# A change to a kernel

A Trainium2 kernel in Tile. Each change is traced through the code before it is run; then its result is given, and at the end why.

## The inputs

The reference program's inputs, by name, type and shape:

~~~text
x: float32 [16, 192, 64, 64]
L0_conv_m0: float32 [192, 3, 1]
L0_conv_m1: float32 [192, 3, 3]
L0_conv_m2: float32 [192, 3, 3]
L0_conv_m3: float32 [192, 1, 3]
L0_conv_b0: float32 [192, 3, 1]
L0_conv_b1: float32 [192, 3, 1]
L0_conv_b2: float32 [192, 3, 1]
L0_conv_b3: float32 [192, 1, 1]
L0_conv_f0: float32 [192, 3, 1]
L0_conv_f1: float32 [192, 3, 1]
L0_conv_f2: float32 [192, 3, 1]
L1_conv_W: float32 [192, 960]
L1_conv_b: float32 [192]
L2_conv_x_proj_weight: float32 [4, 38, 192]
L2_conv_dt_projs_weight: float32 [4, 192, 6]
L2_conv_dt_projs_bias: float32 [4, 192]
L2_conv_A_logs: float32 [768, 16]
L2_conv_Ds: float32 [768]
L3_conv_w3: float32 [192, 1, 3, 3]
L3_conv_w5: float32 [192, 1, 5, 5]
L3_conv_wh: float32 [192, 1, 1, 7]
L3_conv_wv: float32 [192, 1, 7, 1]
L3_conv_pw: float32 [192, 192]
L3_conv_gamma: float32 [192]
L3_conv_beta: float32 [192]
~~~

## The kernel

This version passes the check below. Parts that the changes do not touch are left out, as marked.

~~~python
from contextlib import ExitStack
import numpy as np
import concourse.bass as bass
import concourse.tile as tile
from concourse import mybir
from concourse.bass import ds
from concourse.masks import make_identity
from concourse._compat import with_exitstack
F32 = mybir.dt.float32
BF16 = mybir.dt.bfloat16
AF = mybir.ActivationFunctionType
ALU = mybir.AluOpType
AX = mybir.AxisListType
PSUM = bass.MemoryType.PSUM
DRAM = bass.MemoryType.DRAM
P = 128
C = 192
NT = 3
HW = 64
L = HW * HW
BLOCKS = [(0, 0), (1, 0), (0, 1), (1, 1), (2, 1), (1, 2), (2, 2)]
INTO = [[(n, ji) for n, (ji, jo) in enumerate(BLOCKS) if jo == j] for j in range(NT)]
NG = 6
GR = 96
K, N, R = 4, 16, 6
LC = 1024
NC_ = L // LC
ORDER = (1, 3, 0, 2)
RD = 2 * R
# ... lines 30 to 33 left out
    def __init__(self, tc, engine):
        self._tc, self._engine = tc, engine
# ... lines 36 to 40 left out
class _Engines:
    def __init__(self, tc, in_order):
        nc = tc.nc
        of = (lambda e: _InOrder(tc, e)) if in_order else (lambda e: e)
        self.pe, self.act, self.dve = of(nc.tensor), of(nc.scalar), of(nc.vector)
        self.gps, self.sp = of(nc.gpsimd), of(nc.sync)
        self._in_order, self._table = in_order, None
    def table(self, *names):
        if self._in_order and self._table not in names:
            self._table = names[0]
            self.act.preload_act_table_set(names[0])
TANH = "exp_and_others"
LN = "natural_log_exp_and_others"
SIGMOID = "sigmoid_and_others"
@with_exitstack
def conv_preact_kernel(ctx: ExitStack, tc: tile.TileContext, a: dict):
# ... lines 57 to 59 left out
    npair = x_in.shape[0]
    def row_tiles(ap):
        return ap.rearrange("(j p) l -> p j l", p=P)
    dram = ctx.enter_context(tc.tile_pool(name="dram", bufs=1, space=DRAM))
    x1_d = dram.tile([NT * P, L], F32, name="x1_d")
    x3_d = dram.tile([npair, NT * P, L], F32, name="x3_d")
# ... lines 66 to 73 stand in the diff
    BP = 96
    pick = const.tile([BP, 2 * N], BF16, name="pick")
    pick_mix = const.tile([BP, N, 2, 64], BF16, name="pick_mix")
    for part in range(3):
        rows = slice(32 * part, 32 * part + 32)
        nc.vector.tensor_copy(pick[rows, :], ident[rows, rows])
# ... lines 80 to 84 left out
    def load(name, shape, pool=const):
        t = pool.tile(shape, F32, name="t_" + name, tag="t_" + name)
        nc.sync.dma_start(out=t, in_=a[name])
        return t
    grp = load("grp", [P, len(BLOCKS), P])
    dtw = load("dtw", [RD, K, NT, P])
# ... lines 91 to 94 left out
    wc = const.tile([P, NT, 7, 7], F32, name="wc")
    one_c = const.tile([P, 1], F32, name="one_c")
    minus_c = const.tile([P, 1], F32, name="minus_c")
# ... lines 98 to 107 stand in the diff
    def exp_and_ln():
        tc.keep_in_program_order(nc.scalar.preload_act_table_set("natural_log_exp_and_others"))
    def softplus(o, v, pool, shape, bias=0.0):
        rows = shape[0]
        e = pool.tile([P] + shape[1:], F32, name="sp_e", tag="sp_e")[:rows]
        w1 = pool.tile([P] + shape[1:], F32, name="sp_w", tag="sp_w")[:rows]
        ln = pool.tile([P] + shape[1:], F32, name="sp_l", tag="sp_l")[:rows]
        nc.scalar.activation(e, v, AF.Abs, bias=bias)
        nc.scalar.activation(o, v, AF.Relu, bias=bias)
        nc.scalar.activation(e, e, AF.Exp, scale=-1.0)
        nc.scalar.activation(ln, e, AF.Ln, bias=1.0)
        nc.vector.tensor_scalar(w1, e, 1.0, -1.0, ALU.add, ALU.add)
        nc.gpsimd.tensor_tensor(e, e, w1, ALU.subtract)
        nc.gpsimd.tensor_tensor(ln, ln, e, ALU.add)
        nc.gpsimd.tensor_tensor(o, o, ln, ALU.add)
    exp_and_ln()
    nc.scalar.activation(a_neg, a_neg, AF.Exp)
    nc.vector.tensor_scalar(a_neg, a_neg, -1.0, None, ALU.mult)
    with tc.tile_pool(name="prep", bufs=1) as prep, tc.tile_pool(
        name="prep_ps", bufs=2, space=PSUM
    ) as pps:
        m0 = load("m0", [P, 2 * NG, GR], prep)
        m12 = load("m12", [GR, 2, NG, GR], prep)
# ... lines 131 to 148 stand in the diff
            w12.rearrange("p i g m -> p (i g) m"),
            mask12.unsqueeze(1).to_broadcast([GR, 2 * NG, GR]),
            ALU.mult,
        )
        nc.vector.tensor_tensor(
# ... lines 154 to 181 stand in the diff
        w7x1 = load("w7x1", [P, NT, 7], prep)
        nc.vector.memset(wc, 0.0)
        nc.vector.tensor_copy(wc[:, :, 1:6, 1:6], w5x5)
# ... lines 185 to 188 left out
        ):
            nc.vector.tensor_tensor(part, part, w, ALU.add)
    class Made:
        def __init__(self, n):
            def d(name, shape, dtype=F32):
                return dram.tile(shape, dtype, name=f"{name}{n}")
            self.x2 = d("x2_d", [NT * P, L])
            self.b = d("b_d", [P, L])
            self.c = d("c_d", [P, L])
            self.dt = d("dt_d", [K * RD, L])
            self.bp = d("bp_d", [K, BP, L], BF16)
            self.cp = d("cp_d", [2 * 2 * N, L])
            self.gm = const.tile([P, NT], F32, name=f"gm{n}")
            self.rstd = const.tile([P, NT], F32, name=f"rstd{n}")
    sets = [Made(n) for n in range(2)]
    def image(ap):
        return ap.rearrange("p (h w) -> p h w", w=HW)
    def columns(ap):
        return ap.rearrange("p (h w) -> p w h", w=HW)
    def normalise(eng, o, v, gm, rstd, j):
        eng.tensor_scalar(o, v, gm[:, j : j + 1], rstd[:, j : j + 1], ALU.subtract, ALU.mult)
# ... lines 210 to 215 stand in the diff
        d2 = stat.tile([P, NT], F32, name="d2", tag="d2")
        half = stat.tile([P, NT], F32, name="half", tag="half")
        E.dve.memset(half, -0.5)
        for j in range(NT):
# ... lines 220 to 226 stand in the diff
                        s[:, jo : jo + 1],
                        grp[:, b, :],
                        src[:, ji : ji + 1],
                        start=(n == 0),
                        stop=(n == len(INTO[jo]) - 1),
                    )
                yield
            return s[:, :NT]
        s = yield from mean_of(mean)
        E.dve.tensor_scalar(gm, s, 1.0 / 6.0, None, ALU.mult)
        E.dve.tensor_tensor(d2, mean, gm, ALU.subtract)
        E.dve.tensor_tensor(d2, d2, d2, ALU.mult)
        E.dve.tensor_tensor(d2, d2, mv[:, :, 1], ALU.add)
        s = yield from mean_of(d2)
        E.dve.tensor_scalar(d2, s, 1.0 / 6.0, 1e-5, ALU.mult, ALU.add)
        E.gps.tensor_tensor(rstd, d2, half, ALU.pow)
    def front(i, o, E, ps, deep):
        with tc.tile_pool(name="f_st", bufs=1) as stat:
# ... lines 245 to 249 left out
                def load(u):
                    if u < 4 * NT:
                        j, c = divmod(u, 4)
                        got[u] = pool.tile([P, 1024], F32, name="f0x")
                        E.sp.dma_start(
                            out=got[u], in_=row_tiles(x_in[i])[:, j, 1024 * c : 1024 * c + 1024]
                        )
# ... lines 257 to 266 left out
            yield from group_norm(E, sts[0], stat, ps, gms[0], rstds[0])
            yield
            yield from layer0(i, E, ps, deep, sts[1], gms[0], rstds[0])
            yield from group_norm(E, sts[1], stat, ps, gms[1], rstds[1])
            yield
            yield from layer1(o, E, ps, deep, sts[2], gms[1], rstds[1])
            yield from group_norm(E, sts[2], stat, ps, o.gm, o.rstd)
            yield
            yield from project(o, E, ps)
            yield from split(o, E)
# ... lines 277 to 294 stand in the diff
                        j, c = divmod(ci, 8)
                        xs[ci] = xk.tile([P, 512], F32, name="l0_x", tag=f"l0_x{no}")
# ... lines 297 to 339 stand in the diff
                def advance():
# ... lines 341 to 408 stand in the diff
            name="l1r", bufs=6
        ) as rk:
            w1 = w_.tile([P, len(BLOCKS), 5, P], F32, name="w1s")
            E.sp.dma_start(out=w1, in_=a["w1"])
            xps, xrs, after = {}, {}, []
            def rows(c):
                return max(8 * c - 1, 0), min(8 * c + 9, HW)
            def load(c):
                if c < 8:
                    r0, r1 = rows(c)
                    xp = xps[c] = xk.tile([P, NT, 10, 66], F32, name="l1_xp")
                    E.gps.memset(xp[:, :, :, 0:1], 0.0)
                    E.gps.memset(xp[:, :, :, 65:66], 0.0)
                    if c == 0:
                        E.gps.memset(xp[:, :, 0, 1:65], 0.0)
                    if c == 7:
                        E.gps.memset(xp[:, :, 9, 1:65], 0.0)
                    for j in range(NT):
                        E.sp.dma_start(
                            out=xp[:, j, r0 - 8 * c + 1 : r1 - 8 * c + 1, 1:65],
                            in_=image(row_tiles(x1_d)[:, j, HW * r0 : HW * r1]),
                        )
# ... lines 431 to 437 left out
            def norm(c, j):
                if c < 8:
                    r0, r1 = rows(c)
                    v = xps[c][:, j, r0 - 8 * c + 1 : r1 - 8 * c + 1, 1:65]
                    normalise(E.gps, v, v, gm, rstd, j)
            def done(c, jo, p):
# ... lines 444 to 447 left out
                E.sp.dma_start(out=row_tiles(o.x2)[:, jo, 512 * c : 512 * c + 512], in_=x)
            def advance():
                for g in list(after):
                    if next(g, after) is after:
                        after.remove(g)
# ... lines 453 to 455 left out
            for j in range(NT):
                norm(0, j)
                yield
# ... lines 459 to 465 stand in the diff
                            E.pe.matmul(
                                p,
                                w1[:, b, s, :],
# ... lines 469 to 474 left out
                            if at == 4:
                                load(c + 1)
                            if at == 8:
# ... lines 478 to 484 stand in the diff
                yield
                advance()
            yield
    def project(o, E, ps):
        with tc.tile_pool(name="pjw", bufs=1) as w_, tc.tile_pool(name="pjx", bufs=2) as xk:
            less = w_.tile([P, NT], F32, name="less")
            E.dve.tensor_scalar(less, o.gm, -1.0, None, ALU.mult)
            proj = w_.tile([P, NT, 2 * P + K * RD], F32, name="projs")
            E.sp.dma_start(out=proj, in_=a["proj"])
            xns = {}
            def load(c):
                if c < 8:
                    xns[c] = xk.tile([P, NT, 512], F32, name="pj_x")
                    for j in range(NT):
                        E.sp.dma_start(
                            out=xns[c][:, j, :],
                            in_=row_tiles(o.x2)[:, j, 512 * c : 512 * c + 512],
                        )
            load(0)
            yield
            for c in range(8):
                load(c + 1)
# ... lines 507 to 520 stand in the diff
            yield
    def split(o, E):
        with tc.tile_pool(name="sp1", bufs=1) as one, tc.tile_pool(name="sp2", bufs=2) as two:
            nat = one.tile([P, L], F32, name="nat")
            E.sp.dma_start(out=nat[0:64, :], in_=o.b[0:64, :])
            E.sp.dma_start(out=nat[64:128, :], in_=o.c[0:64, :])
            bts = {}
            def load(m):
                if m < NC_:
                    bts[m] = two.tile([P, LC], F32, name="bt")
                    E.sp.dma_start(out=bts[m][64:128, :], in_=o.b[64:128, LC * m : LC * m + LC])
# ... lines 532 to 534 left out
            for m in range(NC_):
                load(m + 1)
                cs = slice(LC * m, LC * m + LC)
# ... lines 538 to 555 left out
    def scans(i, o, st3, nxt):
        E = _Engines(tc, True)
        with ExitStack() as es:
            def pool(name, bufs, **kw):
                return es.enter_context(tc.tile_pool(name=name, bufs=bufs, **kw))
            one = pool("l2one", 1)
            two = pool("l2two", 2)
            hp = pool("l2h", 6)
            cp = pool("l2c", 4)
# ... lines 565 to 571 stand in the diff
                for k in range(K):
                    for m in range(NC_):
# ... lines 574 to 580 stand in the diff
                return v[:, at // HW : (at + n) // HW, :]
            def load_bp(t):
                if t < T:
                    j, k, at, first = todo[t]
                    bps[t] = two.tile([BP, LC], BF16, name="bp")
                    E.sp.dma_start(out=bps[t], in_=o.bp[k, :, at : at + LC])
            def load_dt(t):
                if t < T:
                    j, k, at, first = todo[t]
                    dts[t] = two.tile([RD, LC], F32, name="dt")
                    src = o.dt[RD * k : RD * k + RD, :]
                    if k % 2 == 0:
                        E.sp.dma_start(out=dts[t], in_=src[:, at : at + LC])
                    else:
                        w0 = at // HW
# ... lines 596 to 606 left out
            def load_xc(t):
                if t < T and todo[t][1] == 0:
                    j, k, at, first = todo[t]
                    xcs[t] = two.tile([P, LC], F32, name="xc")
                    E.sp.dma_start(out=xcs[t], in_=row_tiles(o.x2)[:, j, at : at + LC])
            def skip_xc(t):
                if t < T and todo[t][1] == 0:
                    j, k, at, first = todo[t]
# ... lines 615 to 617 left out
            def load_c(s):
                t, n = divmod(s, N)
                j, k, at, first = todo[t]
                cb = cbs[s] = cp.tile([P, LC], F32, name="cb")
                src, row = (o.c, 64 + 16 * k) if k % 2 == 0 else (o.cp, 16 * (k - 1))
                for b, rows in {
                    0: ((0, slice(0, P)),),
                    1: ((0, slice(0, 64)), (1, slice(64, P))),
                    2: ((1, slice(0, P)),),
                }[j]:
                    r = row + N * b + n
                    E.sp.dma_start(
# ... lines 630 to 663 stand in the diff
                E.act.activation(w1, e, AF.Identity, bias=one_c)
                yield
                E.act.activation(w1, w1, AF.Identity, bias=minus_c)
                yield
                E.table(LN)
                E.act.activation(ln, e, AF.Ln, bias=1.0)
                yield
                E.gps.tensor_tensor(e, e, w1, ALU.subtract)
                yield
                E.gps.tensor_tensor(ln, ln, e, ALU.add)
                yield
                E.gps.tensor_tensor(delta, delta, ln, ALU.add)
                yield
# ... lines 677 to 683 stand in the diff
                dA = dAs[s] = two.tile([P, LC], F32, name="dA")
                E.table(TANH, LN)
                E.act.activation(dA, made[t][0], AF.Exp, scale=a_neg[:, k, j, n : n + 1])
            def spread(s):
                t, n = divmod(s, N)
                j, k, at, first = todo[t]
                pbt = pbs[s] = pb.tile([P, LC], F32, name="pbt")
# ... lines 691 to 695 left out
                for c in range(LC // 512):
                    cs = slice(512 * c, 512 * c + 512)
                    E.pe.matmul(pbt[:, cs], w, bps[t][:, cs], start=True, stop=True)
            def scan(s):
                t, n = divmod(s, N)
                j, k, at, first = todo[t]
                if (j, k) not in state:
                    state[j, k] = sp_.tile([P, N], F32, name="state")
# ... lines 704 to 714 left out
            def add_up(s):
# ... lines 716 to 719 left out
                    ysum[t] = py.tile([P, LC], F32, name="ysum")
# ... lines 721 to 728 left out
                for c in range(LC // 512):
                    cs = slice(512 * c, 512 * c + 512)
                    E.pe.matmul(ysum[t][:, cs], ident, h[:, cs], start=False, stop=(n == N - 1))
                if n == N - 1:
                    E.act.copy(seq(X, k, at, LC), image(ysum[t]))
            def finish(j):
                E.sp.dma_start(out=row_tiles(x3_d[i])[:, j, :], in_=X)
                for c in range(8):
                    E.dve.bn_stats(st3[:, j, c, :], X[:, 512 * c : 512 * c + 512])
                    yield
            load_xn(0)
            load_dt(0)
            load_bp(0)
            load_dt(1)
# ... lines 743 to 749 stand in the diff
                load_c(s)
                decay(s)
# ... lines 752 to 757 stand in the diff
                j, k, at, first = todo[t]
                if s + 2 < total:
                    load_c(s + 2)
# ... lines 761 to 763 left out
                if n == 4:
                    load_xc(t + 1)
                scan(s)
# ... lines 767 to 776 stand in the diff
                    load_xn(j + 1)
                if (t + 1) % (K * NC_) == 0 and n == 5:
                    norm_xn(j + 1)
                if n == 12:
# ... lines 781 to 794 stand in the diff
                for _ in g:
                    pass
    def layer3(i, st3):
        E = _Engines(tc, False)
        with tc.tile_pool(name="l3s", bufs=1) as stat, tc.tile_pool(name="l3x", bufs=1) as xk, tc.tile_pool(
            name="l3w", bufs=1
        ) as w_, tc.tile_pool(name="l3", bufs=2) as wk, tc.tile_pool(
            name="l3_pt", bufs=2, space=PSUM
        ) as pt, tc.tile_pool(name="l3_pz", bufs=4, space=PSUM) as pz:
            S = HW + 6
            xp = xk.tile([P, NT, S, S], F32, name="xp")
            inside = slice(3, 3 + HW)
            for j in range(NT):
                nc.sync.dma_start(
                    out=xp[:, j, inside, inside], in_=image(row_tiles(x3_d[i])[:, j, :])
                )
            pw = load("pw", [P, len(BLOCKS), P], w_)
            diag = w_.tile([P, NT, PE_TAPS, P], F32, name="diag")
            for edge in (slice(0, 3), slice(3 + HW, S)):
# ... lines 814 to 816 left out
            for j in range(NT):
                for t, (ty, tx) in enumerate(TAPS[:PE_TAPS]):
                    nc.gpsimd.tensor_scalar(
                        diag[:, j, t, :], ident, wc[:, j, ty, tx : tx + 1], None, ALU.mult
# ... lines 821 to 827 stand in the diff
                normalise(nc.vector, v, v, gm, rstd, j)
            zst = stat.tile([P, NT, 8, 6], F32, name="zst")
            for c in range(4):
                ys = []
                for j in range(NT):
                    ps = pt.tile([P, 1024], F32, name="l3_p")
                    for h in range(2):
                        for t, (ty, tx) in enumerate(TAPS[:PE_TAPS]):
                            r0 = 16 * c + 8 * h + ty
                            nc.tensor.matmul(
                                ps[:, 512 * h : 512 * h + 512],
# ... lines 839 to 844 left out
                    before = ps
# ... lines 846 to 857 left out
                for jo in range(NT):
                    z = wk.tile([P, 1024], F32, name="z")
                    for h in range(2):
                        ps = pz.tile([P, 512], F32, name="zp", tag="ps")
# ... lines 862 to 869 left out
                        nc.scalar.copy(z[:, 512 * h : 512 * h + 512], ps)
# ... lines 871 to 874 left out
            zmv = stat.tile([P, NT, 2], F32, name="zmv")
            for j in range(NT):
                nc.vector.bn_aggr(zmv[:, j, :], zst[:, j, :, :].rearrange("p c s -> p (c s)"))
            nc.sync.dma_start(out=zstat_d[i], in_=zmv.rearrange("p j s -> p (j s)"))
    def pair(i, q, more):
        with tc.tile_pool(name="st3", bufs=1) as p3:
# ... lines 881 to 888 stand in the diff
        with tc.For_i(0, looped, 2) as i:
            pair(i, 0, i + 1)
# ... lines 891 to 893 left out
    with tc.tile_pool(name="fin", bufs=1) as fin, tc.tile_pool(
        name="fin_ps", bufs=1, space=PSUM
    ) as fps:
        same = load("same", [P, NT, NT, P], fin)
# ... lines 898 to 906 left out
        scale = fin.tile([P, NT], F32, name="scale")
# ... lines 908 to 923 left out
        ps = over_images(zs[:, :, :, 0])
# ... lines 925 to 930 left out
        ps = over_images(dev)
# ... lines 932 to 936 left out
        with tc.tile_pool(name="last", bufs=2) as lp:
# ... lines 938 to 958 left out
def _groups(v):
    return np.ascontiguousarray(v.reshape(NG, 32, 3).transpose(2, 1, 0).reshape(GR, NG))
def _layout(v):
# ... lines 962 to 965 left out
    m0 = v["L0_conv_m0"].reshape(NG, 32, 3)
# ... lines 967 to 972 left out
    o["m12"] = np.zeros((GR, 2, NG, GR), f)
    o["mask12"] = np.zeros((GR, GR), f)
    for n, name in enumerate(("L0_conv_m1", "L0_conv_m2")):
# ... lines 976 to 981 left out
    o["m3"] = np.zeros((GR, NG, 32), f)
    m = v["L0_conv_m3"].reshape(NG, 32, 3)
# ... lines 984 to 990 stand in the diff
    w = v["L1_conv_W"].reshape(C, 5, C).transpose(2, 0, 1)
    o["w1"] = np.ascontiguousarray(_blocks(w).transpose(0, 1, 3, 2))
# ... lines 993 to 996 left out
    for b in range(2):
        of = slice(b * C, (b + 1) * C)
# ... lines 999 to 1020 left out
    same = (row[:, None] == row[None, :]).astype(f).reshape(NT, P, NT, P)
# ... lines 1022 to 1028 left out
    shape = arrays["in_x"].shape
# ... lines 1030 to 1040 left out
~~~

## The check

Each version is built for the chip and then run in the instruction-level simulator with its race detector on. The run must end, and the outputs must be finite and agree with the reference within bounds. A version can fail by a data race, a semaphore race, a deadlock, NaN or inf, wrong values, a read of memory that it has not written, or a refusal by the build. The simulator fills memory that was never written with NaN and refuses most reads of bytes that still belong to an earlier tile. Tile gives a tile its slot at its first write; tiles of one tag take their slots in the order in which the code first writes them, while other ready work may be reordered; a deadlock over slots is found when the kernel is built.

## Change 1, to the kernel above

~~~diff
--- before.py
+++ after.py
@@ -66,8 +66,8 @@
     z_d = dram.tile([npair, NT * P, L], F32, name="z_d")
     zstat_d = dram.tile([npair, P, NT * 2], F32, name="zstat_d")
     w0_d = dram.tile([P, 2 * NG, GR], F32, name="w0_d")
-    w12_d = dram.tile([GR, 2, NG, GR], F32, name="w12_d")
-    w3_d = dram.tile([GR, NG, 32], F32, name="w3_d")
+    wm_d = dram.tile([P, NG, 2 * GR + 32], F32, name="wm_d")
+    wt_d = dram.tile([GR, NG, GR + 64], F32, name="wt_d")
     const = ctx.enter_context(tc.tile_pool(name="const", bufs=1))
     ident = const.tile([P, P], F32, name="ident")
     make_identity(nc, ident)
@@ -98,10 +98,11 @@
     nc.vector.memset(one_c, 1.0)
     nc.vector.memset(minus_c, -1.0)
     tf = const.tile([GR, 3, NG], F32, name="tf")
-    bias0 = const.tile([GR, NG, 2], F32, name="bias0")
-    bias1 = const.tile([GR, NG, 2], F32, name="bias1")
-    bias2 = const.tile([GR, NG, 2], F32, name="bias2")
-    bias3 = const.tile([P, NT, 2], F32, name="bias3")
+    bias = const.tile([GR, 3, NG], F32, name="bias")
+    bias3 = const.tile([P, NT], F32, name="bias3")
+    side = const.tile([P, 2], F32, name="side")
+    nc.vector.memset(side[:, 0:1], -0.5)
+    nc.vector.memset(side[:, 1:2], 0.5)
     nc.vector.tensor_tensor(dsk[:, 0, :], dsk[:, 0, :], dsk[:, 1, :], ALU.add)
     nc.vector.tensor_tensor(dsk[:, 2, :], dsk[:, 2, :], dsk[:, 3, :], ALU.add)
     nc.vector.tensor_tensor(dsk[:, 0, :], dsk[:, 0, :], dsk[:, 2, :], ALU.add)
@@ -131,18 +132,15 @@
         m3 = load("m3", [GR, NG, 32], prep)
         mask0 = load("mask0", [P, 2 * NG, GR], prep)
         mask12 = load("mask12", [GR, GR], prep)
-        m0r = load("m0r", [GR, NG], prep)
         b012 = load("b012", [GR, 3, NG], prep)
         b3c = load("b3c", [P, NT], prep)
         f012 = load("f012", [GR, 3, NG], prep)
         w0 = prep.tile([P, 2 * NG, GR], F32, name="w0")
         w12 = prep.tile([GR, 2, NG, GR], F32, name="w12")
         w3 = prep.tile([GR, NG, 32], F32, name="w3")
-        sp0 = prep.tile([GR, NG], F32, name="sp0")
         softplus(w0, m0, prep, [P, 2 * NG, GR])
         softplus(w12, m12, prep, [GR, 2, NG, GR])
         softplus(w3, m3, prep, [GR, NG, 32])
-        softplus(sp0, m0r, prep, [GR, NG])
         nc.vector.tensor_tensor(w0, w0, mask0, ALU.mult)
         nc.vector.tensor_tensor(
             w12.rearrange("p i g m -> p (i g) m"),
@@ -154,28 +152,54 @@
             w3, w3, mask12[:, 0:32].unsqueeze(1).to_broadcast([GR, NG, 32]), ALU.mult
         )
         nc.scalar.activation(tf, f012, AF.Tanh)
-        for s, off in ((0, -0.5), (1, 0.5)):
-            nc.vector.scalar_tensor_tensor(
-                bias0[:, :, s], sp0, off, b012[:, 0, :], ALU.mult, ALU.add
-            )
-        for i, (src, dst) in enumerate(((bias0, bias1), (bias1, bias2))):
+        nc.vector.tensor_copy(bias[:, 0, :], b012[:, 0, :])
+        for i in range(2):
             for g in range(NG):
-                pb = pps.tile([GR, 2], F32, name="pb", tag="pb")
-                nc.tensor.matmul(pb, w12[:, i, g, :], src[:, g, :], start=True, stop=True)
+                pb = pps.tile([GR, 1], F32, name="pb", tag="pb")
+                nc.tensor.matmul(pb, w12[:, i, g, :], bias[:, i, g : g + 1], start=True, stop=True)
                 nc.vector.tensor_scalar(
-                    dst[:, g, :], pb, b012[:, i + 1, g : g + 1], None, ALU.add
+                    bias[:, i + 1, g : g + 1], pb, b012[:, i + 1, g : g + 1], None, ALU.add
                 )
         for j in range(NT):
-            pb3 = pps.tile([P, 2], F32, name="pb3", tag="pb3")
+            pb3 = pps.tile([P, 1], F32, name="pb3", tag="pb3")
             for q in range(4):
                 g = (4 * j + q) % NG
                 nc.tensor.matmul(
-                    pb3[32 * q : 32 * q + 32, :], w3[:, g, :], bias2[:, g, :], start=True, stop=True
+                    pb3[32 * q : 32 * q + 32, :],
+                    w3[:, g, :],
+                    bias[:, 2, g : g + 1],
+                    start=True,
+                    stop=True,
                 )
-            nc.vector.tensor_scalar(bias3[:, j, :], pb3, b3c[:, j : j + 1], None, ALU.add)
+            nc.vector.tensor_scalar(bias3[:, j : j + 1], pb3, b3c[:, j : j + 1], None, ALU.add)
+        wm = prep.tile([P, NG, 2 * GR + 32], F32, name="wm")
+        wt = prep.tile([GR, NG, GR + 64], F32, name="wt")
+        def product(name, m, n, left_t, right):
+            o = prep.tile([P, P], F32, name=name, tag=name, bufs=2)[:m, :n]
+            p = pps.tile([P, P], F32, name="prod", tag="prod")[:m, :n]
+            nc.tensor.matmul(p, left_t, right, start=True, stop=True)
+            nc.vector.tensor_copy(o, p)
+            return o
+        for g in range(NG):
+            r = 32 * (g % 4)
+            w1, w2 = w12[:, 0, g, :], w12[:, 1, g, :]
+            w1_t = product("w1_t", GR, GR, w1, ident[:GR, :GR])
+            w2_t = product("w2_t", GR, GR, w2, ident[:GR, :GR])
+            into = prep.tile([GR, P], F32, name="into", tag="into", bufs=2)
+            nc.vector.tensor_scalar(into[:, :GR], ident[:GR, :GR], tf[:, 0, g : g + 1], None, ALU.mult)
+            nc.vector.tensor_copy(
+                into[:, GR:], product("w0_t", GR, 32, w0[:, g, :], ident[:, r : r + 32])
+            )
+            w23 = product("w23", GR, 32, w2_t, w3[:, g, :])
+            w12_ = product("w1w2", GR, GR, w1_t, w2)
+            w123 = product("w123", GR, 32, w1_t, w23)
+            for o, n, m in ((0, GR, w1), (GR, GR, w12_), (2 * GR, 32, w123)):
+                nc.vector.tensor_copy(wm[:, g, o : o + n], product("m", P, n, into, m))
+            for o, n, m, b in ((0, GR, w2, 1), (GR, 32, w23, 1), (GR + 32, 32, w3[:, g, :], 2)):
+                nc.vector.tensor_scalar(wt[:, g, o : o + n], m, tf[:, b, g : g + 1], None, ALU.mult)
         nc.sync.dma_start(out=w0_d, in_=w0)
-        nc.sync.dma_start(out=w12_d, in_=w12)
-        nc.sync.dma_start(out=w3_d, in_=w3)
+        nc.sync.dma_start(out=wm_d, in_=wm)
+        nc.sync.dma_start(out=wt_d, in_=wt)
         w3x3 = load("w3x3", [P, NT, 3, 3], prep)
         w5x5 = load("w5x5", [P, NT, 5, 5], prep)
         w1x7 = load("w1x7", [P, NT, 7], prep)
@@ -210,6 +234,13 @@
     def on_scalar(E, o, v, less, rstd, j):
         E.act.activation(o, v, AF.Identity, bias=less[:, j : j + 1])
         E.act.activation(o, o, AF.Copy, scale=rstd[:, j : j + 1])
+    class Banks:
+        def __init__(self, pool, many):
+            self._pool, self._turn, self._many = pool, 0, many
+        def __call__(self, name, which=None):
+            if which is None:
+                which = self._turn = (self._turn + 1) % self._many
+            return self._pool.tile([P, 512], F32, name=name, tag=f"ps{which}")
     def group_norm(E, st, stat, ps, gm, rstd):
         mv = stat.tile([P, NT, 2], F32, name="mv", tag="mv")
         mean = stat.tile([P, NT], F32, name="mean", tag="mean")
@@ -220,7 +251,7 @@
             E.dve.bn_aggr(mv[:, j, :], st[:, j, :, :].rearrange("p c s -> p (c s)"))
         E.dve.tensor_copy(mean, mv[:, :, 0])
         def mean_of(src):
-            s = ps.tile([P, 512], F32, name="gn_sum", tag="ps")
+            s = ps("gn_sum")
             for jo in range(NT):
                 for n, (b, ji) in enumerate(INTO[jo]):
                     E.pe.matmul(
@@ -277,18 +308,17 @@
     def layer0(i, E, ps, deep, st, gm, rstd):
         with tc.tile_pool(name="l0w", bufs=1) as w_, tc.tile_pool(name="l0x", bufs=4) as xk, tc.tile_pool(
             name="l0", bufs=2
-        ) as wk:
+        ) as wk, tc.tile_pool(name="l0m", bufs=3) as mk:
             less = w_.tile([P, NT], F32, name="less")
             E.dve.tensor_scalar(less, gm, -1.0, None, ALU.mult)
             w0 = w_.tile([P, 2 * NG, GR], F32, name="w0s")
-            w12 = w_.tile([GR, 2, NG, GR], F32, name="w12s")
-            w3 = w_.tile([GR, NG, 32], F32, name="w3s")
+            wm = w_.tile([P, NG, 2 * GR + 32], F32, name="wms")
+            wt = w_.tile([GR, NG, GR + 64], F32, name="wts")
             E.sp.dma_start(out=w0, in_=w0_d)
-            E.sp.dma_start(out=w12, in_=w12_d)
-            E.sp.dma_start(out=w3, in_=w3_d)
-            biases = (bias0, bias1, bias2)
+            E.sp.dma_start(out=wm, in_=wm_d)
+            E.sp.dma_start(out=wt, in_=wt_d)
             def stream(chunks, no):
-                xs, xns, lus, tails = {}, {}, {}, []
+                xs, xms, m0s, lus, tails = {}, {}, {}, {}, []
                 def load(at):
                     if at < len(chunks):
                         ci = chunks[at]
@@ -297,43 +327,58 @@
                         E.sp.dma_start(
                             out=xs[ci], in_=row_tiles(x_in[i])[:, j, 512 * c : 512 * c + 512]
                         )
-                def norm(at):
+                def norm(at, step):
                     if at < len(chunks):
                         ci = chunks[at]
-                        xns[ci] = wk.tile([P, 512], F32, name="l0_xn", tag=f"l0_xn{no}")
-                        on_scalar(E, xns[ci], xs[ci], less, rstd, ci // 8)
-                def act(p, t, b, g):
-                    for s in range(2):
-                        t[s] = wk.tile([GR, 512], F32, name="t", tag=f"t{s}{no}")
-                        E.table(TANH, SIGMOID)
-                        E.act.activation(t[s], p[s], AF.Tanh, bias=biases[b][:, g, s : s + 1])
-                def combine(p, t, b, g):
-                    out = []
-                    for s in range(2):
-                        l = wk.tile([GR, 512], F32, name="l", tag=f"l{s}{no}")
-                        E.dve.scalar_tensor_tensor(
-                            l, t[s], tf[:, b, g : g + 1], p[s], ALU.mult, ALU.add
+                        j = ci // 8
+                        if step == 0:
+                            xms[ci] = wk.tile([P, 2, 512], F32, name="l0_xm", tag=f"l0_xm{no}")
+                            E.act.activation(
+                                xms[ci][:, 0, :], xs[ci], AF.Identity, bias=less[:, j : j + 1]
+                            )
+                        else:
+                            for s in (1, 0):
+                                E.act.activation(
+                                    xms[ci][:, s, :],
+                                    xms[ci][:, 0, :],
+                                    AF.Identity,
+                                    scale=rstd[:, j : j + 1],
+                                    bias=side[:, s : s + 1],
+                                )
+                units = [(ci, h, q) for ci in chunks for h in range(2) for q in range(4)]
+                def x_rows(u):
+                    if u < len(units):
+                        ci, h, q = units[u]
+                        m0s[u] = mk.tile([P, 2, 256], F32, name="m0", tag=f"m0{no}")
+                        E.sp.dma_start(
+                            out=m0s[u][GR:, :, :],
+                            in_=xms[ci][32 * q : 32 * q + 32, :, 256 * h : 256 * h + 256],
                         )
-                        out.append(l)
-                    return out
+                def sides(t):
+                    return t.rearrange("p (s l) -> p s l", s=2)
+                def tanh(t, p, b, g):
+                    E.table(TANH, SIGMOID)
+                    E.act.activation(t, p, AF.Tanh, bias=bias[:, b, g : g + 1])
                 def tail(ci):
                     j, c = divmod(ci, 8)
                     lu, x = lus.pop(ci), xs.pop(ci)
                     sg = wk.tile([P, 512], F32, name="sg", tag=f"sg{no}")
                     E.gps.tensor_tensor(sg, lu[:, 0, :], lu[:, 1, :], ALU.add)
                     yield
+                    yield
                     E.act.activation(sg, sg, AF.Sign)
                     yield
                     E.gps.tensor_tensor(lu, lu, sg.unsqueeze(1).to_broadcast([P, 2, 512]), ALU.mult)
+                    yield
                     yield
                     E.table(SIGMOID)
                     E.act.activation(lu, lu, AF.Sigmoid, scale=-1.0)
                     yield
                     E.gps.tensor_tensor(sg, lu[:, 1, :], lu[:, 0, :], ALU.subtract)
                     yield
-                    E.act.activation(sg, sg, AF.Abs)
-                    yield
-                    E.dve.scalar_tensor_tensor(x, sg, 1e-6, x, ALU.max, ALU.add)
+                    yield
+                    yield
+                    E.dve.scalar_tensor_tensor(x, sg, 1e-6, x, ALU.abs_max, ALU.add)
                     yield
                     E.dve.bn_stats(st[:, j, c, :], x)
                     E.sp.dma_start(out=row_tiles(x1_d)[:, j, 512 * c : 512 * c + 512], in_=x)
@@ -341,68 +386,94 @@
                     for g in list(tails):
                         if next(g, tails) is tails:
                             tails.remove(g)
-                units = [(*divmod(ci, 8), q) for ci in chunks for q in range(4)]
-                def first(u):
-                    j, c, q = units[u]
-                    p0 = ps.tile([GR, 512], F32, name="p0", tag="ps")
-                    E.pe.matmul(p0, w0[:, 4 * j + q, :], xns[8 * j + c], start=True, stop=True)
-                    t = [None, None]
-                    act([p0, p0], t, 0, (4 * j + q) % NG)
-                    return [p0, p0], t
+                def close(before):
+                    if before is None:
+                        return
+                    (ci, h, q), p3, t2 = before
+                    j = ci // 8
+                    g = (4 * j + q) % NG
+                    rows = slice(32 * q, 32 * q + 32)
+                    E.pe.matmul(p3[rows, :], wt[:, g, GR + 32 :], t2, start=False, stop=True)
+                    if q == 3:
+                        if h == 0:
+                            lus[ci] = wk.tile([P, 2, 512], F32, name="lu", tag=f"lu{no}")
+                        E.act.activation(
+                            lus[ci][:, :, 256 * h : 256 * h + 256],
+                            sides(p3),
+                            AF.Identity,
+                            bias=bias3[:, j : j + 1],
+                        )
+                        if h == 1:
+                            tails.append(tail(ci))
                 load(0)
                 load(1)
-                yield
-                norm(0)
-                yield
-                p, t = first(0)
-                for u, (j, c, q) in enumerate(units):
-                    ci, g = 8 * j + c, (4 * j + q) % NG
-                    for b in range(2):
-                        yield
-                        advance()
-                        if b == 1 and q == 2:
-                            load(u // 4 + 2)
-                        if b == 1 and q == 3:
-                            norm(u // 4 + 1)
-                        l = combine(p, t, b, g)
-                        p = []
-                        for s in range(2):
-                            p1 = ps.tile([GR, 512], F32, name="p1", tag="ps")
-                            E.pe.matmul(p1, w12[:, b, g, :], l[s], start=True, stop=True)
-                            p.append(p1)
-                        t = [None, None]
-                        act(p, t, b + 1, g)
-                    yield
+                yield "l0"
+                norm(0, 0)
+                yield "l0"
+                norm(0, 1)
+                yield "l0"
+                x_rows(0)
+                x_rows(1)
+                yield "l0"
+                before, p3 = None, None
+                for u, (ci, h, q) in enumerate(units):
+                    j, at = ci // 8, u // 8
+                    g = (4 * j + q) % NG
+                    rows = slice(32 * q, 32 * q + 32)
                     advance()
-                    l = combine(p, t, 2, g)
+                    m0 = m0s.pop(u)
+                    p = ps("p", 2 * no)[:GR]
+                    E.pe.matmul(
+                        p,
+                        w0[:, 4 * j + q, :],
+                        xms[ci][:, :, 256 * h : 256 * h + 256],
+                        start=True,
+                        stop=True,
+                    )
+                    tanh(m0[:GR], sides(p), 0, g)
+                    close(before)
+                    x_rows(u + 2)
+                    yield "l0"
+                    advance()
+                    p = ps("p", 2 * no)[:GR]
+                    E.pe.matmul(p, wm[:, g, :GR], m0, start=True, stop=True)
+                    t1 = wk.tile([GR, 512], F32, name="t1", tag=f"t1{no}")
+                    tanh(t1, p, 1, g)
                     if q == 0:
-                        lus[ci] = wk.tile([P, 2, 512], F32, name="lu", tag=f"lu{no}")
-                    rows = slice(32 * q, 32 * q + 32)
-                    p3s = []
-                    for s in range(2):
-                        p3 = ps.tile([P, 512], F32, name="p3", tag="ps")
-                        E.pe.matmul(p3[rows, :], w3[:, g, :], l[s], start=True, stop=True)
-                        E.act.activation(
-                            lus[ci][rows, s, :], p3[rows, :], AF.Identity, bias=bias3[rows, j, s : s + 1]
-                        )
-                    if u + 1 < len(units):
-                        p, t = first(u + 1)
-                    if q == 3:
-                        xns.pop(ci)
-                        tails.append(tail(ci))
+                        p3 = ps("p3", 2 * no + 1)
+                    E.pe.matmul(p3[rows, :], wm[:, g, 2 * GR :], m0, start=True, stop=False)
+                    if h == 0 and q == 2:
+                        load(at + 2)
+                    if h == 1 and q < 2:
+                        norm(at + 1, q)
+                    yield "l0"
+                    advance()
+                    p = ps("p", 2 * no)[:GR]
+                    E.pe.matmul(p, wm[:, g, GR : 2 * GR], m0, start=True, stop=False)
+                    E.pe.matmul(p, wt[:, g, :GR], t1, start=False, stop=True)
+                    t2 = wk.tile([GR, 512], F32, name="t2", tag=f"t2{no}")
+                    tanh(t2, p, 2, g)
+                    E.pe.matmul(p3[rows, :], wt[:, g, GR : GR + 32], t1, start=False, stop=False)
+                    before = (ci, h, q), p3, t2
+                    if h == 1 and q == 3:
+                        xms.pop(ci)
+                    yield "l0"
+                close(before)
                 while tails:
-                    yield
+                    yield "l0"
                     advance()
                 yield
             streams = [stream(list(range(n, 8 * NT, 3)), n) for n in range(3)] if deep else [
                 stream(list(range(8 * NT)), 0)
             ]
             while streams:
+                kind = None
                 for g in list(streams):
-                    if next(g, streams) is streams:
+                    kind = next(g, streams)
+                    if kind is streams:
                         streams.remove(g)
                 if streams:
-                    yield
+                    yield kind
             yield
     def layer1(o, E, ps, deep, st, gm, rstd):
         with tc.tile_pool(name="l1w", bufs=1) as w_, tc.tile_pool(name="l1x", bufs=2) as xk, tc.tile_pool(
@@ -459,7 +530,7 @@
             for c in range(8):
                 at = 0
                 for jo in range(NT):
-                    p = ps.tile([P, 512], F32, name="l1_p", tag="ps")
+                    p = ps("l1_p")
                     n, last = 0, 5 * len(INTO[jo]) - 1
                     for b, ji in INTO[jo]:
                         for s, (dy, dx) in enumerate(((0, 0), (0, 1), (0, -1), (1, 0), (-1, 0))):
@@ -478,7 +549,7 @@
                                 load_r(c + 1)
                             if at in (15, 20, 25):
                                 norm(c + 1, at // 5 - 3)
-                            yield
+                            yield 1 / 3
                             advance()
                     after.append(done(c, jo, p))
             while after:
@@ -507,14 +578,14 @@
                 xn = xns.pop(c)
                 for j in range(NT):
                     on_scalar(E, xn[:, j, :], xn[:, j, :], less, o.rstd, j)
-                    yield
+                    yield 0.4
                 for to, d0, m in ((o.b, 0, P), (o.c, P, P), (o.dt, 2 * P, K * RD)):
-                    p = ps.tile([P, 512], F32, name="pj_p", tag="ps")[:m]
+                    p = ps("pj_p")[:m]
                     for j in range(NT):
                         E.pe.matmul(
                             p, proj[:, j, d0 : d0 + m], xn[:, j, :], start=(j == 0), stop=(j == NT - 1)
                         )
-                        yield
+                        yield 0.4
                     r = xk.tile([P, 512], F32, name="pj_r", tag="pj_r")[:m]
                     E.act.copy(r, p)
                     E.sp.dma_start(out=to[:, 512 * c : 512 * c + 512], in_=r)
@@ -565,7 +636,7 @@
             sp_ = pool("l2s", 3)
             pb = pool("l2_pb", 2, space=PSUM)
             py = pool("l2_py", 1, space=PSUM)
-            ps = pool("l2_ps", 2, space=PSUM)
+            ps = Banks(pool("l2_ps", 1, space=PSUM), 2)
             X = one.tile([P, L], F32, name="X")
             todo = []
             for j in range(NT):
@@ -574,7 +645,7 @@
                         todo.append((j, k, (m if k < 2 else NC_ - 1 - m) * LC, m == 0))
             T = len(todo)
             total = T * N
-            xns, xcs, state, bps, dts, made, ysum, pds = {}, {}, {}, {}, {}, {}, {}, {}
+            xns, xcs, state, bps, dts, made, ysum = {}, {}, {}, {}, {}, {}, {}
             cbs, dAs, pbs, hs = {}, {}, {}, {}
             def seq(t, k, at, n):
                 v = image(t) if k % 2 == 0 else columns(t)
@@ -630,34 +701,28 @@
                         out=cb[rows, :],
                         in_=src[r : r + 1, at : at + LC].to_broadcast([rows.stop - rows.start, LC]),
                     )
-            def step_v(t):
-                j, k, at, first = todo[t]
-                ps_ = pds[t] = pb.tile([P, LC], F32, name="pbt")
-                v = dts.pop(t)
-                if k % 2:
-                    v = v.rearrange("p (h w) -> p w h", w=LC // HW)
-                else:
-                    v = image(v)
-                n = v.shape[1] // 2
-                for h in range(2):
-                    E.pe.matmul(
-                        ps_[:, 512 * h : 512 * h + 512],
-                        dtw[:, k, j, :],
-                        v[:, n * h : n * h + n, :],
-                        start=True,
-                        stop=True,
-                    )
             def step_rest(t):
                 j, k, at, first = todo[t]
                 bias = dtb[:, k, j : j + 1]
-                v = pds.pop(t)
+                dt = dts.pop(t)
+                if k % 2:
+                    dt = dt.rearrange("p (h w) -> p w h", w=LC // HW)
+                else:
+                    dt = image(dt)
                 delta = two.tile([P, LC], F32, name="delta")
                 e = one.tile([P, LC], F32, name="sp_e")
                 w1 = one.tile([P, LC], F32, name="sp_w")
                 ln = one.tile([P, LC], F32, name="sp_l")
-                E.act.activation(e, v, AF.Abs, bias=bias)
-                E.act.activation(delta, v, AF.Relu, bias=bias)
-                yield
+                n = dt.shape[1] // 2
+                for h in range(2):
+                    v = ps("v", 0)
+                    cs = slice(512 * h, 512 * h + 512)
+                    E.pe.matmul(
+                        v, dtw[:, k, j, :], dt[:, n * h : n * h + n, :], start=True, stop=True
+                    )
+                    E.act.activation(e[:, cs], v, AF.Abs, bias=bias)
+                    E.act.activation(delta[:, cs], v, AF.Relu, bias=bias)
+                    yield
                 E.table(TANH, LN)
                 E.act.activation(e, e, AF.Exp, scale=-1.0)
                 yield
@@ -677,7 +742,7 @@
                 du = two.tile([P, LC], F32, name="du")
                 E.gps.tensor_tensor(image(du), image(delta), seq(xns[j], k, at, LC), ALU.mult)
                 made[t] = delta, du
-            when_step = (0, 1, 3, 4, 5, 7, 9, 11, 13)
+            when_step = (0, 1, 2, 3, 4, 5, 7, 9, 11, 13)
             def decay(s):
                 t, n = divmod(s, N)
                 j, k, at, first = todo[t]
@@ -743,7 +808,6 @@
             load_xc(0)
             norm_xn(0)
             skip_xc(0)
-            step_v(0)
             for _ in step_rest(0):
                 pass
             for s in range(2):
@@ -752,6 +816,7 @@
                 spread(s)
             fr = front(*nxt, E, ps, False) if nxt is not None else iter(())
             fin = iter(())
+            kind = None
             gstep = None
             for s in range(total):
                 t, n = divmod(s, N)
@@ -767,10 +832,7 @@
                 if s + 2 < total:
                     decay(s + 2)
                 if n == 0:
-                    gstep = iter(())
-                    if t + 1 < T:
-                        step_v(t + 1)
-                        gstep = step_rest(t + 1)
+                    gstep = step_rest(t + 1) if t + 1 < T else iter(())
                 if s + 2 < total:
                     spread(s + 2)
                 if (t + 2) % (K * NC_) == 0 and n == 14:
@@ -781,14 +843,21 @@
                     skip_xc(t + 1)
                 if n > 3:
                     next(fin, None)
-                if n > 0:
-                    next(fr, None)
+                if kind != "l0":
+                    done = 0
+                    while done < 0.99 and kind != "l0":
+                        kind = next(fr, 1)
+                        done += kind if isinstance(kind, float) else 1
+                elif n not in (0, 5):
+                    kind = next(fr, None)
                 if n in when_step:
                     next(gstep, None)
                 if s >= LATE:
                     add_up(s - LATE)
                     if (s - LATE + 1) % (K * NC_ * N) == 0:
                         fin = finish(j - 1)
+                if kind == "l0" and n in (7, 9, 11, 13, 15):
+                    kind = next(fr, None)
             for s in range(total - LATE, total):
                 add_up(s)
             for g in (finish(NT - 1), fr):
@@ -821,7 +890,8 @@
                     )
             gm = stat.tile([P, NT], F32, name="gm")
             rstd = stat.tile([P, NT], F32, name="rstd")
-            for _ in group_norm(E, st3, stat, pz, gm, rstd):
+            banks = lambda name: pz.tile([P, 512], F32, name=name, tag="ps")
+            for _ in group_norm(E, st3, stat, banks, gm, rstd):
                 pass
             for j in range(NT):
                 v = xp[:, j, inside, inside]
@@ -881,8 +951,8 @@
             st3 = p3.tile([P, NT, 8, 6], F32, name="st3")
             scans(i, sets[q], st3, None if more is None else (more, sets[1 - q]))
             layer3(i, st3)
-    with tc.tile_pool(name="f_ps", bufs=8, space=PSUM) as ps:
-        for _ in front(0, sets[0], _Engines(tc, False), ps, True):
+    with tc.tile_pool(name="f_ps", bufs=1, space=PSUM) as ps:
+        for _ in front(0, sets[0], _Engines(tc, False), Banks(ps, 8), True):
             pass
     looped = max(npair - 2, 0) // 2 * 2
     if looped:
@@ -984,7 +1054,6 @@
     for i in range(3):
         for g in range(NG):
             o["m3"][32 * i + c32, g, c32] = m[g, :, i]
-    o["m0r"] = _groups(v["L0_conv_m0"][:, :, 0])
     o["b012"] = np.stack([_groups(v[f"L0_conv_b{n}"][:, :, 0]) for n in range(3)], axis=1)
     o["f012"] = np.stack([_groups(v[f"L0_conv_f{n}"][:, :, 0]) for n in range(3)], axis=1)
     o["b3c"] = _rows(v["L0_conv_b3"][:, 0, 0])
~~~

### Trace

1. The hunks in order.
- DRAM: `w12_d`, `w3_d` become `wm_d` [128, 6, 224] and `wt_d` [96, 6, 160].
- Constants: `bias` [96, 3, 6], `bias3` [128, 3], `side` with -0.5 and 0.5. `sp0` and `m0r` go.
- prep: one-column biases, and products through PSUM tag `prod` into `wm` and `wt`.
- `Banks`: PSUM tags `ps0`.. of one slot each. `group_norm` takes its tile from it.
- `layer0`: both sides in one 512-column matmul, SBUF to SBUF DMA into rows 96..127 of `m0`, banks `2*no` and `2*no + 1`.
- `layer1` and `project`: tiles from `Banks`, fractional yields.
- `scans`: `Banks(..., 2)`, `step_v` removed, `v = ps("v", 0)` inside `step_rest`, ten entries in `when_step`, new pacing of `fr`.
- `layer3`: a lambda over `pz`. Front: `Banks(ps, 8)`. Host: `m0r` removed.

2. Products. `product` gives `left_t.T @ right`. `w1_t` is w1 transposed, so `product("w1w2", .., w1_t, w2)` is w1·w2, `w23` is w2·w3 and `w123` is w1·w2·w3. `into` has diag(tf0) in columns 0..95 and w0ᵀ restricted to rows r..r+31 in columns 96..127; `into.T @ m` fills all 128 rows. For g=0 r=0, for g=5 r=32, which matches j=1, q=1. All columns are written: 96+96+32=224 and 96+32+32=160. The copies read PSUM on VectorE and write SBUF. Closed.

3. Does `layer0` keep the same sum? Layer 1 is wm·[tanh0; x] with x shifted by -0.5 or 0.5; layer 2 adds `wt[:, g, :GR]` on `t1`; p3 adds `GR:GR+32` on `t1` and `GR+32:` on `t2`. Each skip term appears once. The cumulative `bias` holds constants only, since the offset now travels in x. `norm` step 1 writes s=1 first, then s=0 in place, so slot 0 is still intact for s=1. `ALU.abs_max` with 1e-6 stands for Abs then max. Algebra closes.

4. `m0` slots: three per stream. `x_rows(0)` and `x_rows(1)` come first; at u=0 `x_rows(2)` takes the third. At u=1 `x_rows(3)` needs the slot of m0[0], last read in u=0's third phase. At u=6 (h=1, q=2) `x_rows(8)` reads the next chunk's `xms`, made by `norm(at+1, 0)` and `norm(at+1, 1)` at u=4 and u=5. At the end, `u < len(units)` stops it. Tile tracks the DMA, and rows 0..95 come from `tanh`. Closed.

5. Do open groups in p3 clear one another? Quadrant q starts in phase 2 of unit q and ends with `close(before)` in the next unit; quadrant q+1 starts with `start=True` after it, in another quadrant. The Trainium skill's PSUM page says a first matmul clears bits over the bank times the quadrants written. Quadrants are disjoint and each output is 32 partitions high, so no bits are lost. p lives in another bank. In phase 3, p's two matmuls have only each other in bank `2*no`.

6. PSUM space in `scans`: `l2_pb` 2 slots × 2 banks, `l2_py` 2 banks, `ps0` and `ps1` 2 banks: 8 in all. The deep front has 8 tags, 8 banks. `prep_ps` has `pb`, `pb3`, `prod` × 2 = 6. All fit.

7. Who shares `ps0` in `scans`? In `layer0`, p is taken, multiplied and read by `tanh` without a yield in between, so `v` of `step_rest` always finds p's last reader ahead of it in program order. p3 stays open across yields, but in `ps1`. No cycle during layer 0.

8. `layer1` takes `p = ps("l1_p")` with no `which`, hence `(self._turn + 1) % 2`: banks alternate 1, 0, 1, 0. The tile stays open over 5·len(INTO[jo]) matmuls, 10, 15, 10 for jo = 0, 1, 2, with `yield 1 / 3` after each. The loop in `scans` stops after three of these (1/3·3 = 1.0 ≥ 0.99) and then runs `next(gstep, None)` when n is in `when_step`. At n=0 and n=1 that step issues `v = ps("v", 0)` and its matmul. Can this land while `l1_p` holds `ps0` with matmuls still to come?

9. Take a group in bank 0 with three of ten matmuls traced. `v`'s first write needs the only slot of `ps0`, so it needs every access of `l1_p`, including matmuls 4 to 10 and the evacuation in `done`. Those matmuls are traced later on `E.pe`. `E = _Engines(tc, True)` wraps the tensor engine in `_InOrder`, so matmul 4 stands behind `v`'s matmul. `v` waits on matmul 4 and matmul 4 waits on `v`. The body of `_InOrder` is partly left out, but its name and flag state the order. The removed `step_v` took its tile from `pb`, which `front` never touches, so this sharing is new.

10. Does the phase always avoid it? Layer 1 has 8·35 = 280 yields, about 93 steps, so about six n=0/n=1 pairs fall in it, 48 yields apart. Over two chunks (70 yields) bank b's groups are traced in 0..9, 25..34, 45..59 and the other bank's in the rest. Offsets modulo 70 are x, x+48, x+26, x+4, x+52, x+30, each also with 3 added. Starting at x=10, the next visits are 58 and 36: one is in bank b's range and the others are not. Only a few starts (x = 1 and 36 among them) keep all visits in one bank's range, and that must then be bank 1. The phase depends on left-out yields of `front`, so escape is possible but narrow.

11. `project` repeats the hazard: `p = ps("pj_p")`, three matmuls with `yield 0.4`, then `E.act.copy(r, p)`. Three yields make 1.2, so a step often ends with p full and not yet copied. If p is in bank 0, `v` waits for the copy, while `E.act` orders Abs of `v` before that copy: the same cycle through ScalarE. Chunks of four steps put the n=0, n=1 pair beside a held bank 0 in most alignments. `group_norm` also yields while holding `gn_sum`.

12. The `l0` guard `n not in (0, 5)` covers only layer 0; for other kinds `fr` advances at n=0 and n=1 as well. Layer 1 falls inside the 768 steps: layer 0 needs about 580 yields at 19 per 16 steps, about 490 steps, which leaves room. The path needs `nxt` not None, which `pair` passes when another pair follows.

13. Weighed: the algebra, has_written bits, `m0` slots and PSUM space close. What remains is the one-slot tag `ps0`, requested by `step_rest` while an unfinished in-order group from `layer1` or `project` holds it. That cycle would be found at build time, before any value is computed. The forecast is a slot deadlock, with doubt only over a lucky phase or the unseen wrapper.

Verdict before the run: it deadlocks (chance of passing: 20 in 100).

### Result

The version deadlocked.

~~~text
DeadlockException: Deadlock detected!
Tile v_5788 (needed by I-5789, InstMatmult from kernel.py::39) is waiting for a slot of tag 'ps0' of pool 'l2_ps' (bufs=1); all of that tag's slots are held by gn_sum_5781.
Tile cb_5837 (needed by I-5838, InstDMACopy from kernel.py::39) is waiting for a slot of tag 'cb' (without tag= or offset=, a tile's tag is its name) of pool 'l2c' (bufs=4); all of that tag's slots are held by cb_5749, cb_5765, cb_5794, cb_5815.
If the tiles on a line above must be live at the same time, raise bufs= for their tag or give some of them another tag.
  line 1106, in kernel: with tile.TileContext(nc) as tc:
~~~

## Trying a fix

Step 11 names this holder and step 9 the cycle: `v_5788` wants the single `ps0` slot held by `gn_sum_5781`, whose later matmuls stand behind it. The second line's four `cb` slots are likely the stalled scans. `v` needs a PSUM slot that `front` never holds, traced before `spread`.

~~~diff
--- before.py
+++ after.py
@@ -715,13 +715,13 @@
                 ln = one.tile([P, LC], F32, name="sp_l")
                 n = dt.shape[1] // 2
+                v = pb.tile([P, LC], F32, name="pbt")
                 for h in range(2):
-                    v = ps("v", 0)
                     cs = slice(512 * h, 512 * h + 512)
                     E.pe.matmul(
-                        v, dtw[:, k, j, :], dt[:, n * h : n * h + n, :], start=True, stop=True
+                        v[:, cs], dtw[:, k, j, :], dt[:, n * h : n * h + n, :], start=True, stop=True
                     )
-                    E.act.activation(e[:, cs], v, AF.Abs, bias=bias)
-                    E.act.activation(delta[:, cs], v, AF.Relu, bias=bias)
-                    yield
+                E.act.activation(e, v, AF.Abs, bias=bias)
+                E.act.activation(delta, v, AF.Relu, bias=bias)
+                yield
                 E.table(TANH, LN)
                 E.act.activation(e, e, AF.Exp, scale=-1.0)
@@ -743,5 +743,5 @@
                 E.gps.tensor_tensor(image(du), image(delta), seq(xns[j], k, at, LC), ALU.mult)
                 made[t] = delta, du
-            when_step = (0, 1, 2, 3, 4, 5, 7, 9, 11, 13)
+            when_step = (1, 3, 4, 5, 7, 9, 11, 13)
             def decay(s):
                 t, n = divmod(s, N)
@@ -834,4 +834,5 @@
                 if n == 0:
                     gstep = step_rest(t + 1) if t + 1 < T else iter(())
+                    next(gstep, None)
                 if s + 2 < total:
                     spread(s + 2)
~~~

At n=0 `v` takes the `pbt` slot that `scan(s)` has finished with, and both its readers are traced before `spread(s + 2)` asks for that slot. Every wait then points to earlier code. PSUM stays at 8 banks; eight yields match one early call plus eight entries of `when_step`. `l1_p` and `pj_p` lose their rival in `ps0` too. The risk left is a second fault in the new `layer0` or in numbers never yet run. Chance of passing: 82 in 100.

The patched version was refused by the build.

~~~text
DOES NOT COMPILE: (TensorScalarPtr: I-1319)Source Kernel "kernel:"File "kernel.py",line 381 [INTERNAL_ERROR] [NCC_IXCG864] ISA check failed
 6# 0x000056124B32A59B in bin/walrus_driver
[cut]
~~~

### A second try, on top of the first

The run shows the slot deadlock gone, and a fault that it hid now stops the build: the first cause and patch stand. The message refuses instruction I-1319, a `TensorScalarPtr` at line 381 of `kernel.py`, with `ISA check failed`; the rest is cut. Counting from the hunk that starts at line 327, line 381 is `E.dve.scalar_tensor_tensor(x, sg, 1e-6, x, ALU.max_abs, ALU.add)` in substance: the printed operator is `ALU.abs_max`. The version that passes had `ALU.max` there with the same operands, after an `AF.Abs`, so the operator is the only difference and very likely what is refused. A repair has to supply the absolute value separately; the earlier `AF.Abs` is known to build. No other printed line uses `ALU.abs_max`.

~~~diff
--- before.py
+++ after.py
@@ -377,7 +377,8 @@
                     E.gps.tensor_tensor(sg, lu[:, 1, :], lu[:, 0, :], ALU.subtract)
                     yield
-                    yield
-                    yield
-                    E.dve.scalar_tensor_tensor(x, sg, 1e-6, x, ALU.abs_max, ALU.add)
+                    E.act.activation(sg, sg, AF.Abs)
+                    yield
+                    yield
+                    E.dve.scalar_tensor_tensor(x, sg, 1e-6, x, ALU.max, ALU.add)
                     yield
                     E.dve.bn_stats(st[:, j, c, :], x)
~~~

The Abs and max pair is the one that the passing version builds, and it gives the same value as the refused operator. The tail keeps its three yields, so slots of `lu` and `l0_x` are held as long as before. Abs follows the subtraction in program order and adds no backward wait. The build already came past slot placement; what remains is another refusal or a wrong value in the `layer0` code, not yet simulated. Chance of passing: 83 in 100.

The patched version passed the check.

The pass confirms the patch; nothing ran on a chip. It cures the fault, giving up `v` in `ps0` and the tail without Abs. A bank of `ps` not held open would also do, so "`v` needs a PSUM slot that `front` never holds" is too strong. The operator is `ALU.abs_max`, not `ALU.max_abs`. That `scan(s)` has finished with its `pbt` slot, and "every wait", rest on left-out lines.

## Why change 1 failed

A one-slot tag passes on only after the last access of its holder, so a request traced before that access must not stand ahead of it on an in-order engine. The rule comes from the message and the code. Before the change `v` was a `pbt` tile of pool `l2_pb`, which `front` never uses, so a tile that `front` held open could not block its slot. Within that pool `step_v` was traced before `spread(s + 2)`, and `if n > 0` kept `front` from advancing between the matmuls of `step_v` and the Abs and Relu that read their output.

The second fault is one of encoding. The instruction check refused `ALU.abs_max` as the first operator of `scalar_tensor_tensor` and accepts `ALU.max` with the same operands, so the absolute value has to come from an instruction of its own.

On a chip. The build stops while the instructions are being ordered, so no program exists and nothing reaches a chip.

The trace in hindsight. The forecast was right. Steps 8 and 9 decided it, and they hold for a one-slot tag that `step_rest` requests while `front` holds it open across a yield with an access still to come that waits for the request, through an engine's order or through data. Recounted and correct: 10, 15, 10 matmuls, 280 yields, 19 advances per 16 steps, 8 banks.

Step 3 took `ALU.abs_max` as a matter of algebra and did not ask whether the instruction accepts it. The build refused it once the deadlock was gone.

The reported holder, `gn_sum`, got one clause at the end of step 11, and step 13 blamed "layer1 or project" instead. The same mechanism covers those cases, but neither was the first failure, so step 10's question about the phase of layer 1 stays unanswered. Step 9 rested on the partly left-out `_InOrder`. In the patched version `v` uses no bank of `ps`, so the phase of `front` no longer matters to it. The pass also bears out the sums, the `m0` slots and the PSUM space that steps 3 to 6 closed.

To carry over. When a tile is moved to a one-slot tag shared with a generator interleaved on in-order engines, list every tile of that tag the generator keeps across a yield, short reductions such as `gn_sum` included. Where the new request can fall between such a tile's first write and last read, check that no access still to come waits for the request, through an engine's order or through data. Check also that an instruction accepts an operator that is new to it: algebra does not settle that.
